# A change to a kernel

A Trainium2 kernel in raw Bass for eight cores. Each change is traced through the code before it is run; then its result is given, and at the end why.

## The inputs

From the reference program:

~~~python
kernel_name = 'mk_vit_tower_cls_d1_tok_img512_d41d87'
~~~

The reference program's inputs, by name, type and shape, before any split over the cores:

~~~text
x: float32 [16, 32, 32, 29]
cls_tok: float32 [1, 1, 512]
L0_tok_W: float32 [29, 512]
L0_attn_log_lambda: float32 [128]
L0_attn_B: float32 [128, 512]
L0_attn_C: float32 [512, 128]
L0_attn_log_dt: float32 []
L0_ffn_Wa: float32 [3, 160, 160]
L0_ffn_ba: float32 [3, 160]
L0_ffn_Ws: float32 [3, 160, 160]
L0_ffn_bs: float32 [3, 160]
~~~

## The kernel

This version passes the check below. Parts that the changes do not touch are left out, as marked.

~~~python
import math
from contextlib import ExitStack
import numpy as np
import concourse.bass as bass
from concourse import mybir
F32 = mybir.dt.float32
F32R = mybir.dt.float32r
BF16 = mybir.dt.bfloat16
I32 = mybir.dt.int32
ALU = mybir.AluOpType
ACT = mybir.ActivationFunctionType
AX = mybir.AxisListType
P = 128
# ... lines 14 to 17 left out
BLK = 32
NB = P // BLK
# ... lines 20 to 30 left out
KF = 64
MAGIC = 1.5 * 2.0 ** 23
C_IDENT, C_NTRI, C_SLOT, C_NIBW, C_HOT, C_VAR, C_ROW, C_END = np.cumsum(
    [0, P, P, SLOTS, FIELDS * NIB, NIB, 8, 1]).tolist()
F_MAIN, F_MAIN_REM, F_REM_MAIN, F_REM, F_W3, F_B3, F_END = np.cumsum([0, 2 * P, 2 * BLK, 2 * P, P, 3 * BLK, 1]).tolist()
# ... lines 36 to 42 left out
def constants(pe, batch):
    k = np.zeros((P, C_END), np.float32)
    i = np.arange(P)
    k[:, C_IDENT:C_NTRI] = np.eye(P)
    k[:, C_NTRI:C_SLOT] = -(i[:, None] >= i[None, :]).astype(np.float32)
# ... lines 48 to 51 left out
    k[:, C_VAR:C_ROW] = wide.var(axis=1).reshape(8, P).T
    k[:, C_ROW] = i < batch
    return k
def after(eng, sem, count):
    if count > 0:
        eng.wait_ge(sem, count)
def vit_layer(nc, x_rep, x_nat, bw, lam, consts, peT_in, pe, wc, cls, ffn, wf, out):
    BATCH, D = out.shape[0], out.shape[2]
    TOK = out.shape[1] - 1
    NS = P
    F = x_nat.shape[1]
    GT = GROUP
    TPG = GT // P
    TILES = TOK // P
    G = BATCH * TOK // GT
# ... lines 67 to 73 stand in the diff
    def tile0(g):
        return TPG * ((g - 1) // BATCH)
    def h_index(g, c):
        return c if g == 1 else 1 + TPG * (g - 1) + c
    more = []
# ... lines 79 to 84 left out
    with ctx:
        def sb(name, shape, dt=F32):
            return ctx.enter_context(nc.sbuf_tensor(name, shape, dt))
        def sem(name):
            return ctx.enter_context(nc.semaphore(name))
        BW = sb("BW", [P, DC, RG])
        W4T = sb("W4T", [P, DC, NB, BLK])
        lam_sb = sb("lam_sb", [P, 2 + NS + TILES])
        t_col = lam_sb[:, 2 + NS:]
        log_decay = sb("log_decay", [P, 2 + NS])
        k_sb = sb("k_sb", [P, C_END])
        ident = k_sb[:, C_IDENT:C_NTRI]
        slot_no, hot = k_sb[:, C_SLOT:C_NIBW], k_sb[:, C_HOT:C_VAR]
        nib_w = k_sb[:, C_NIBW:C_HOT]
        var_pe = k_sb[:, C_VAR:C_ROW]
        row_mask = k_sb[:, C_ROW:C_END]
        ntri_bf = sb("ntri_bf", [P, P], BF16)
        ones_bf = sb("ones_bf", [P, P], BF16)
        mean_ones = sb("mean_ones", [P, P])
        ones5 = sb("ones5", [P, TPG + 1])
        peT = sb("peT", [P, TILES, DC, P])
        pe_sb = sb("pe_sb", [P, TILES, D])
        BW2 = sb("BW2", [P, DC, RG])
        pe_u = sb("pe_u", [P, TILES, RG])
# ... lines 109 to 115 stand in the diff
        ratio = sb("ratio", [P, TOK])
        weight = sb("weight", [P, TILES, NS])
        cls_sb = sb("cls_sb", [P, D + DC])
        cls_st, cls_mv, cls_ve, cls_sd = (sb(n, [P, w]) for n, w in (("cls_st", 6), ("cls_mv", 2), ("cls_ve", 1), ("cls_sd", 1)))
        root_of_one = sb("root_of_one", [P, 1])
        cls_r = sb("cls_r", [P, 4])
        clsT = sb("clsT", [P, DC])
        carry_cls = sb("carry_cls", [P, 1])
        stateT_cls = sb("stateT_cls", [P, P])
        ffn_sb = sb("ffn_sb", [P, F_END])
        w2_main = ffn_sb[:, F_MAIN:F_MAIN_REM].rearrange("p (m k) -> p m k", m=2)
        w2_main_rem = ffn_sb[:, F_MAIN_REM:F_REM_MAIN].rearrange("p (m k) -> p m k", m=2)
        w2_rem_main = ffn_sb[:, F_REM_MAIN:F_REM].rearrange("p (m k) -> p m k", m=2)
        w2_rem = ffn_sb[:, F_REM:F_W3]
        w3 = ffn_sb[:, F_W3:F_B3].rearrange("p (k r) -> p k r", k=3)
        b3 = ffn_sb[0:3 * BLK, F_B3:F_END]
        wf_sb = sb("wf_sb", [KF, 8, P])
        w_feat = sb("w_feat", [KF, 8, P], F32R)
        xr = sb("xr", [P, G, GT])
        xT = sb("xT", [P, G, GT], F32R)
# ... lines 136 to 139 left out
        state_in = sb("state_in", [P, 2, TPG, NS])
# ... lines 141 to 168 left out
        y3 = sb("y3", [3 * BLK, SLOTS])
        y3m = sb("y3m", [SLOTS, 3, 3, 2])
        res, res_up, res_int = sb("res", [SLOTS, 3]), sb("res_up", [SLOTS, 2]), sb("res_int", [SLOTS, 2])
        delta = sb("delta", [SLOTS, DELTA + 1], BF16)
        bank = [ctx.enter_context(nc.psum_tensor(f"bank{n}", [P, 512], F32)) for n in range(8)]
        ps_scan = bank[2]
        ps_h = bank[3:5]
# ... lines 176 to 189 stand in the diff
            sem(n) for n in ("cls_step", "cls_root", "clsT_ready", "cls_state", "cls_ready"))
        pe_proj, pe_copied = sem("pe_proj"), sem("pe_copied")
        w_hi, w_split, wf_hi, wf_split, rows_zeroed, bf_ready = (
            sem(n) for n in ("w_hi", "w_split", "wf_hi", "wf_split", "rows_zeroed", "bf_ready"))
        first_hi, first_split, x_hi, x_split, u_ready, w_doubled = (
            sem(n) for n in ("first_hi", "first_split", "x_hi", "x_split", "u_ready", "w_doubled"))
        var_summed, var_shifted, ve1_ready, sd1_ready = (sem(n) for n in ("var_summed", "var_shifted", "ve1_ready", "sd1_ready"))
        root1 = [sem(f"root1_{n}") for n in range(4)]
        state_scaled, state_turned, stateT_ready = (sem(n) for n in ("state_scaled", "state_turned", "stateT_ready"))
        h_ready, h_added, h_centre, h_squared, ve2_ready, sd2_ready, scale_done, o_scaled = (
            sem(n) for n in ("h_ready", "h_added", "h_centre", "h_squared", "ve2_ready", "sd2_ready", "scale_done", "o_scaled"))
        root2 = [sem(f"root2_{n}") for n in range(4)]
        thr_step, thr_ready, marks_done, row_masked, both_done, masks_done, active_done, sum_done = (
            sem(n) for n in ("thr_step", "thr_ready", "marks_done", "row_masked", "both_done", "masks_done", "active_done", "sum_done"))
        hits_done, max_done, nib_done, op_step, op_done, op_hi, op_split, feat_done, rows_ready = (
            sem(n) for n in ("hits_done", "max_done", "nib_done", "op_step", "op_done", "op_hi", "op_split", "feat_done", "rows_ready"))
        slots_ready, slot_done, over_step, over_ready = (
            sem(n) for n in ("slots_ready", "slot_done", "over_step", "over_ready"))
        sel_ready, gather_ready, selT_ready, gather_copied, selT_copied = (
            sem(n) for n in ("sel_ready", "gather_ready", "selT_ready", "gather_copied", "selT_copied"))
        l1_ready, l1_rem_ready, relu1, relu1_rem, l2_ready, relu2 = (
            sem(n) for n in ("l1_ready", "l1_rem_ready", "relu1", "relu1_rem", "l2_ready", "relu2"))
        y3_parts, y3_biased, y3_ready = (sem(n) for n in ("y3_parts", "y3_biased", "y3_ready"))
        y3_masked, res_done, res_rounded, res_back, delta_ready, spread_ready, o_done = (
            sem(n) for n in ("y3_masked", "res_done", "res_rounded", "res_back", "delta_ready", "spread_ready", "o_done"))
        o_stored, o_restored = sem("o_stored"), sem("o_restored")
        block = ctx.enter_context(nc.Block())
# ... lines 217 to 223 stand in the diff
            first = 1 + P * tile0(g)
            return out[(g - 1) % BATCH, first:first + GT, :].rearrange("(c p) d -> p c d", p=P)
        @block.sync
        def _(sp):
            def load_x(part, groups):
                a, b = groups
                sp.dma_start(xr[:, a:b, :], x_rep[:, a * GT:b * GT].rearrange("p (g n) -> p g n", n=GT)
# ... lines 231 to 259 stand in the diff
                sp.dma_start(rows_of(g), o_sb[:, h_index(g, 0):h_index(g, TPG), :]).then_inc(o_stored, 16)
                if g == 1:
                    sp.dma_start(out[:, 0, :], o_sb[0:BATCH, TPG, :]).then_inc(o_stored, 16)
            sp.wait_ge(o_scaled, G)
            mine = slice(h_index(G, 0), h_index(G, TPG))
            for cols in (slice(0, OUT_LO), slice(RES_END, D)):
                sp.dma_start(rows_of(G)[:, :, cols], o_sb[:, mine, cols]).then_inc(o_stored, 16)
            sp.wait_ge(o_done, G)
            sp.dma_start(rows_of(G)[:, :, OUT_LO:RES_END], o_sb[:, mine, OUT_LO:RES_END]).then_inc(o_stored, 16)
            sp.wait_ge(o_stored, 16 * STORES)
            sp.wait_ge(over_ready, 1)
            again = sp.value_load(over_flag[0:1, 0:1], min_val=0, max_val=1)
            with sp.If(again > 0):
                sp.wait_ge(o_done, PASSES)
                for g in range(1, G + 1):
                    sp.dma_start(rows_of(g)[:, :, OUT_LO:RES_END],
                                 o_sb[:, h_index(g, 0):h_index(g, TPG), OUT_LO:RES_END]).then_inc(o_restored, 16)
                sp.dma_start(out[:, 0, :], o_sb[0:BATCH, TPG, :]).then_inc(o_restored, 16)
                sp.wait_ge(o_restored, 16 * (G + 1))
            sp.nop()
        @block.gpsimd
        def _(pool):
            g_ = nc.gpsimd
# ... lines 283 to 291 stand in the diff
                pool.wait_ge(ld_xr[min(g - 1, 2)], 16)
                g_.tensor_scalar(xT[:, g - 1, :], xr[:, g - 1, :], 1.0, None, ALU.mult).then_inc(x_hi, 1)
                pool.wait_ge(x_hi, g - 1)
                g_.tensor_tensor(xT[64:P, g - 1, :], xr[64:P, g - 1, :], xT[64:P, g - 1, :].bitcast(F32), ALU.subtract
                                 ).then_inc(x_split, 1)
                pool.wait_ge(x_split, g - 1)
            split_x(2)
            pool.wait_ge(ld_k, 16)
            g_.tensor_copy(ntri_bf[:, :], k_sb[:, C_NTRI:C_SLOT]).then_inc(bf_ready, 1)
            pool.wait_ge(bf_ready, 1)
            pool.wait_ge(wf_hi, 1)
            r = slice(BLK, KF)
            g_.tensor_tensor(w_feat[r, :, :], wf_sb[r, :, :], w_feat[r, :, :].bitcast(F32), ALU.subtract).then_inc(wf_split, 1)
            pool.wait_ge(wf_split, 1)
            for g in range(1, G + 1):
                if g + 2 <= G:
                    split_x(g + 2)
                nt, T, mine = tiles(g), slice(0, tiles(g)), own(g)
                pool.wait_ge(root2[3], g)
                g_.tensor_scalar(out_scale[:, mine], rs2[:, 3, T], 1.0, None, ALU.add)
                g_.tensor_tensor(out_bias[:, mine], h_neg[:, mine], rs2[:, 3, T], ALU.mult).then_inc(scale_done, 1)
                g_.tensor_tensor(op_c[:, T, :], h1[:, mine, X_OP:X_OP + 2], h_neg[:, mine].unsqueeze(2).to_broadcast([P, nt, 2]), ALU.add
                                 ).then_inc(op_step, 1)
                pool.wait_ge(op_step, g)
                g_.tensor_tensor(op_y[:, T, :], op_c[:, T, :], rs2[:, 3, T].unsqueeze(2).to_broadcast([P, nt, 2]), ALU.mult
# ... lines 317 to 319 left out
                g_.tensor_copy(feat[:, T, 4:8:2], op_y[:, T, :]).then_inc(op_hi, 1)
                pool.wait_ge(op_hi, g)
                g_.tensor_tensor(feat[:, T, 5:8:2], op_y[:, T, :], feat[:, T, 4:8:2].bitcast(F32), ALU.subtract).then_inc(op_split, 1)
                if g < G:
# ... lines 324 to 326 left out
                    for c in range(nt):
                        ins = g_.tensor_scalar(sel[:, g % 2, c, :], slot_no, slot_of[:, h_index(g, c):h_index(g, c) + 1], None, ALU.is_equal)
                    ins.then_inc(sel_ready, 1)
        @block.scalar
        def _(act):
            a = nc.scalar
            act.wait_ge(ld_lam, 16)
# ... lines 334 to 346 stand in the diff
            def sqrt1(g):
                act.wait_ge(ve1_ready, g)
                a.activation(sd1[:, :], ve1[:, :], ACT.Sqrt).then_inc(sd1_ready, 1)
            def sqrt2(g):
                act.wait_ge(ve2_ready, g)
                a.activation(sd2[:, 0:tiles(g)], ve2[:, 0:tiles(g)], ACT.Sqrt).then_inc(sd2_ready, 1)
            def square(g, c):
                i = h_index(g, c)
                act.wait_ge(h_added, i + 1)
                a.activation(o_sb[:, i, :], h1[:, i, :], ACT.Square, bias=h_sum[:, i:i + 1], scale=-float(D), accum_out=h_sq[:, i:i + 1]
# ... lines 357 to 364 left out
            def copy_gather(n, g):
                act.wait_ge(gather_ready, n)
                a.copy(featT[:, :], ps_c[0:KF, P:P + SLOTS])
                if tiles(g) > TPG:
                    after(act, spread_ready, n - 1)
                    a.copy(selT[:, TPG, :], ps_c[0:SLOTS, 3 * P:4 * P])
                after(act, y3_masked, n - 1)
                a.copy(slot_mask[:, :], ps_c[0:SLOTS, 2 * P:2 * P + 2]).then_inc(gather_copied, 1)
# ... lines 373 to 377 left out
            def copy_selT(n):
                act.wait_ge(selT_ready, n)
                after(act, spread_ready, n - 1)
                a.copy(selT[:, 0:TPG, :], ps_sel[0:SLOTS, :].rearrange("p (c t) -> p c t", t=P)).then_inc(selT_copied, 1)
            def hidden2(n):
                act.wait_ge(l2_ready, n)
                after(act, y3_parts, n - 1)
                a.activation(hid2[:, :, :], ps_hid[:, 0:3, :], ACT.Relu).then_inc(relu2, 1)
            def bias_y3(n):
                act.wait_ge(ld_ffn, 16)
# ... lines 388 to 404 stand in the diff
                g, e = s + 1, s + 2
                if s == 0:
                    square(g, 0)
# ... lines 408 to 416 stand in the diff
                elif s < G - 1:
                    square(g, 0)
                    sqrt1(e)
                    square(g, 1)
                    copy_gather(s, s)
# ... lines 422 to 429 left out
                elif s == G - 1:
# ... lines 431 to 453 left out
                    copy_selT(n)
                    hidden2(n)
                    bias_y3(n)
            act.nop()
        @block.vector
# ... lines 459 to 464 stand in the diff
            v.tensor_scalar(log_decay[:, :], lam_sb[:, 0:2 + NS], lam_sb[:, 1:2], -1.0, ALU.mult, ALU.mult).then_inc(ld_step, 1)
            v.tensor_scalar(rate[:, :], lam_sb[:, 0:1], lam_sb[:, 1:2], 0.0, ALU.mult, ALU.max).then_inc(ld_step, 1)
            dve.wait_ge(ld_step, 2)
            v.tensor_scalar(log_decay[:, :], log_decay[:, :], 0.0, None, ALU.min).then_inc(ld_step, 1)
            def clip(n):
                for c in range(TPG * n, TPG * (n + 1)):
                    ins = v.tensor_scalar(weight[:, c, :], log_decay[:, 2:2 + NS], t_col[:, c:c + 1], -30.0, ALU.mult, ALU.max)
                ins.then_inc(clip_done, 1)
            def clip_turned(n):
                cols = slice(GT * n, GT * (n + 1))
                v.tensor_scalar(ratio[:, cols], t_row[:, cols], log_decay[:, 0:1], 30.0, ALU.mult, ALU.add).then_inc(room_left, 1)
                dve.wait_ge(room_left, n + 1)
# ... lines 477 to 503 stand in the diff
                dve.wait_ge(cls_step, 1)
                v.bn_aggr(cls_mv[:, :], cls_st[:, :]).then_inc(cls_step, 1)
                dve.wait_ge(cls_step, 2)
                v.tensor_scalar(clsT[:, :], cls_sb[:, D:D + DC], cls_mv[:, 0:1], None, ALU.subtract).then_inc(clsT_ready, 1)
                v.tensor_scalar(cls_ve[:, :], cls_mv[:, 1:2], EPS, None, ALU.add).then_inc(cls_step, 1)
            def cls_norm(k):
# ... lines 510 to 512 left out
                elif k == 1:
                    dve.wait_ge(cls_step, 4)
                    v.tensor_tensor(cls_r[:, 1:2], cls_r[:, 0:1], cls_r[:, 0:1], ALU.mult).then_inc(cls_step, 1)
                elif k == 2:
                    dve.wait_ge(cls_step, 5)
                    v.scalar_tensor_tensor(cls_r[:, 2:3], cls_r[:, 1:2], -0.5, cls_ve[:, :], ALU.mult, ALU.mult).then_inc(cls_step, 1)
                else:
                    dve.wait_ge(cls_step, 6)
                    v.scalar_tensor_tensor(cls_r[:, 3:4], cls_r[:, 2:3], 1.5, cls_r[:, 0:1], ALU.add, ALU.mult).then_inc(cls_step, 1)
            def cls_carry():
                dve.wait_ge(cls_step, 7)
                dve.wait_ge(cls_state, 1)
                v.tensor_tensor(carry_cls[:, :], bank[7][:, 0:1], cls_r[:, 3:4], ALU.mult).then_inc(cls_step, 1)
                dve.wait_ge(cls_step, 8)
                v.tensor_copy(stateT_cls[:, :], carry_cls[:, 0:1].to_broadcast([P, P])).then_inc(cls_ready, 1)
            def u_var(g):
                dve.wait_ge(u_ready, g)
                dve.wait_ge(ld_xn[min(g - 1, 2)], 16)
                for c in range(TPG):
                    ins = v.scalar_tensor_tensor(q_prod[:, c, :], u_tile(c)[:, NS:NS + F], 1.0 / D, x_in[:, g - 1, c, :],
                                                 ALU.mult, ALU.mult, accum_out=q_sum[:, c:c + 1])
                ins.then_inc(var_summed, 1)
            def u_var_pe(g):
                t0 = tile0(g)
                dve.wait_ge(var_summed, g)
                v.tensor_tensor(ve1[:, :], q_sum[:, :], var_pe[:, t0:t0 + TPG], ALU.add).then_inc(var_shifted, 1)
            def u_var_eps(g):
                dve.wait_ge(var_shifted, g)
                v.tensor_scalar(ve1[:, :], ve1[:, :], 0.0, EPS, ALU.max, ALU.add).then_inc(ve1_ready, 1)
            def newton(k, sems, n, t, sd, ve, nt):
# ... lines 543 to 546 left out
                elif k == 1:
                    ins = v.tensor_tensor(t[:, 1, 0:nt], t[:, 0, 0:nt], t[:, 0, 0:nt], ALU.mult)
                elif k == 2:
                    ins = v.scalar_tensor_tensor(t[:, 2, 0:nt], t[:, 1, 0:nt], -0.5, ve, ALU.mult, ALU.mult)
                else:
                    ins = v.scalar_tensor_tensor(t[:, 3, 0:nt], t[:, 2, 0:nt], 1.5, t[:, 0, 0:nt], ALU.add, ALU.mult)
# ... lines 553 to 563 left out
            def u_scale(g, c):
# ... lines 565 to 567 left out
                ins = v.scalar_tensor_tensor(state_in[:, g % 2, c, :], u_tile(c)[:, 0:NS], rs1[:, 3, c:c + 1],
                                             weight[:, tile0(g) + c, :], ALU.mult, ALU.mult)
                ins.then_inc(state_scaled, 1)
            def recur(g, part):
                cols = slice(part * GT // 2, (part + 1) * GT // 2)
# ... lines 573 to 577 left out
                elif tile0(g):
# ... lines 579 to 584 left out
                v.tensor_tensor_scan(stateT[:, g % 2, cols], ratio[:, first + cols.start:first + cols.stop], ps_scan[:, cols],
                                     start, ALU.mult, ALU.add).then_inc(stateT_ready, 1)
            def h_add(g, c):
                i = h_index(g, c)
                dve.wait_ge(h_ready, i + 1)
                base = pe_sb[:, tile0(g) + c, :] if c < TPG else cls_sb[:, 0:D]
                if c < TPG:
                    dve.wait_ge(ld_pe[(tile0(g) + c) // 2], 16)
                v.scalar_tensor_tensor(h1[:, i, :], ps_h[i % 2][:, :], 1.0, base, ALU.mult, ALU.add,
                                       accum_out=h_sum[:, i:i + 1]).then_inc(h_added, 1)
            def h_eps(g):
                dve.wait_ge(h_squared, h_index(g, tiles(g) - 1) + 1)
                v.tensor_scalar(ve2[:, 0:tiles(g)], h_sq[:, own(g)], 1.0 / D ** 3, EPS, ALU.mult, ALU.add).then_inc(ve2_ready, 1)
                v.tensor_scalar(h_neg[:, own(g)], h_sum[:, own(g)], -1.0 / D, None, ALU.mult).then_inc(h_centre, 1)
            def h_norm(g):
                T, mine = slice(0, tiles(g)), own(g)
                dve.wait_ge(root2[3], g)
                dve.wait_ge(h_centre, g)
                v.scalar_tensor_tensor(thr[:, T], ve2[:, T], HALF, rs2[:, 3, T], ALU.mult, ALU.mult).then_inc(thr_step, 1)
                dve.wait_ge(thr_step, g)
                v.tensor_tensor(thr[:, T], thr[:, T], h_neg[:, mine], ALU.subtract).then_inc(thr_ready, 1)
            def mark_active(g):
                nt, T, mine = tiles(g), slice(0, tiles(g)), own(g)
                dve.wait_ge(thr_ready, g)
                v.tensor_tensor(marks[:, T, :], h1[:, mine, 0:3], thr[:, T].unsqueeze(2).to_broadcast([P, nt, 3]), ALU.is_gt
                                ).then_inc(marks_done, 1)
                for c in range(nt):
                    ins = v.scalar_tensor_tensor(first_hit[:, c, :], h1[:, h_index(g, c), ALU_LO:ALU_LO + FIELDS * NIB],
                                                 thr[:, c:c + 1], nib_w, ALU.is_gt, ALU.mult)
                    if c == 0:
                        dve.wait_ge(marks_done, g)
                        if nt > TPG:
                            v.tensor_tensor(marks[:, TPG, :], marks[:, TPG, :], row_mask.to_broadcast([P, 3]), ALU.mult
                                            ).then_inc(row_masked, 1)
                            dve.wait_ge(row_masked, 1)
                        v.tensor_tensor(both[:, T, :], marks[:, T, 1:3], marks[:, T, 0:1].to_broadcast([P, nt, 2]), ALU.mult
                                        ).then_inc(both_done, 1)
                    elif c == 1:
# ... lines 623 to 625 left out
                    elif c == 2:
                        dve.wait_ge(masks_done, g)
                        after(dve, slots_ready, g - 1)
                        v.tensor_tensor(active[:, T], masks[:, mine, 0].bitcast(F32), masks[:, mine, 1].bitcast(F32), ALU.add
# ... lines 630 to 632 left out
                v.tensor_tensor_scan(active_sum[:, T], ones5[:, T], active[:, T], 0.0, ALU.mult, ALU.add).then_inc(sum_done, 1)
            def features(g, k):
                nt, T, mine = tiles(g), slice(0, tiles(g)), own(g)
                if k == 0:
                    dve.wait_ge(hits_done, g)
                    v.reduce_max(hit_max[:, T, :], first_hit[:, T, :].rearrange("p c (f k) -> p c f k", f=FIELDS), axis=AX.X
                                 ).then_inc(max_done, 1)
                elif k == 1:
                    dve.wait_ge(max_done, g)
                    v.tensor_scalar(hit_pos[:, T, :], hit_max[:, T, :], -1.0, float(NIB), ALU.mult, ALU.add).then_inc(nib_done, 1)
                elif k == 2:
                    dve.wait_ge(nib_done, g)
                    v.scalar_tensor_tensor(feat[:, T, 0:4], hit_max[:, T, :], 0.0, hit_pos[:, T, :], ALU.is_gt, ALU.mult
                                           ).then_inc(feat_done, 1)
                else:
# ... lines 648 to 650 left out
                    for m in range(2):
                        ins = v.tensor_tensor(
                            feat_rows[:, mine, 0:KF].rearrange("p c (d f) -> p c d f", d=2)[:, :, :, NFEAT * m:NFEAT * (m + 1)],
                            feat[:, T, :].bitcast(F32).unsqueeze(2).to_broadcast([P, nt, 2, NFEAT]),
                            masks[:, mine, m:m + 1].bitcast(F32).unsqueeze(3).to_broadcast([P, nt, 2, NFEAT]), ALU.mult)
                    ins.then_inc(rows_ready, 1)
            def number_slots(g):
                nt, T = tiles(g), slice(0, tiles(g))
                dve.wait_ge(slots_ready, g)
                v.scalar_tensor_tensor(slot_of[:, own(g)], active[:, T], SLOT_BASE, ps_sel[:, 0:nt], ALU.mult, ALU.add
                                       ).then_inc(slot_done, 1)
                v.tensor_scalar(over[:, g - 1:g], ps_sel[:, 8:9], float(SLOTS), None, ALU.is_gt).then_inc(over_step, 1)
# ... lines 663 to 670 left out
            def result(n, k):
                if k == 0:
                    dve.wait_ge(y3_ready, n)
                    dve.wait_ge(gather_copied, n)
                    v.tensor_tensor(y3m[:, :, :, :].rearrange("p o k m -> p k o m"),
                                    ps_c[0:SLOTS, 0:3 * BLK].rearrange("p (k r) -> p k r", k=3)[:, :, 0:6].rearrange("p k (o m) -> p k o m", m=2),
                                    slot_mask[:, :].unsqueeze(1).unsqueeze(1).to_broadcast([SLOTS, 3, 3, 2]), ALU.mult).then_inc(y3_masked, 1)
                elif k == 1:
                    dve.wait_ge(y3_masked, n)
                    v.reduce_sum(res[:, :], y3m[:, :, :, :].rearrange("p o k m -> p o (k m)"), axis=AX.X).then_inc(res_done, 1)
                elif k == 2:
                    dve.wait_ge(res_done, n)
                    v.tensor_scalar(res_up[:, :], res[:, 0:2], 0.0, MAGIC, ALU.max, ALU.add).then_inc(res_rounded, 1)
                elif k == 3:
                    dve.wait_ge(res_rounded, n)
                    v.tensor_scalar(res_int[:, :], res_up[:, :], -MAGIC, float(NIB - 1), ALU.add, ALU.min).then_inc(res_back, 1)
                    after(dve, spread_ready, n - 1)
                    v.tensor_scalar(delta[:, 2 * NIB:DELTA], res[:, 2:3], HALF, HALF, ALU.is_gt, ALU.mult)
                else:
                    dve.wait_ge(res_back, n)
                    v.tensor_tensor(delta[:, 0:2 * NIB].rearrange("p (o k) -> p o k", o=2),
                                    hot[0:SLOTS, :].unsqueeze(1).to_broadcast([SLOTS, 2, NIB]),
                                    res_int[:, :].unsqueeze(2).to_broadcast([SLOTS, 2, NIB]), ALU.is_equal).then_inc(delta_ready, 1)
            def add_result(n, g):
                nt = tiles(g)
                dve.wait_ge(spread_ready, n)
                dve.wait_ge(o_scaled, g)
                cols = o_sb[:, own(g), OUT_LO:OUT_LO + DELTA]
                v.scalar_tensor_tensor(cols, ps_c[:, 0:nt * DELTA].rearrange("p (c k) -> p c k", k=DELTA), 2.0, cols,
                                       ALU.mult, ALU.add).then_inc(o_done, 1)
            cls_mean()
# ... lines 702 to 709 stand in the diff
            u_var_eps(1)
            for k in range(4):
                newton1(k, 1)
                cls_norm(k)
            dve.wait_ge(weight_ready, 1)
            u_scale(1, 0)
            cls_carry()
# ... lines 717 to 723 stand in the diff
            h_add(1, 0)
            h_add(1, 1)
            u_var(2)
            u_var_pe(2)
            u_var_eps(2)
            for s in range(G + 1):
# ... lines 730 to 761 left out
                elif s < G - 1:
# ... lines 763 to 800 left out
                elif s == G - 1:
# ... lines 802 to 832 left out
                if g == G:
                    dve.wait_ge(over_step, G)
                    v.reduce_max(over_any[:, :], over[:, :], axis=AX.X).then_inc(over_step, 1)
# ... lines 836 to 839 left out
            with dve.If(again > 0):
                dve.wait_ge(o_stored, 16 * STORES)
                for n, g, j in more:
                    v.tensor_scalar(slot_more[:, 0:tiles(g)], slot_of[:, own(g)], float(-SLOTS * j), None, ALU.add
# ... lines 844 to 849 left out
            v.memset(over_any[:, :], 0.0)
        @block.tensor
        def _(pe_):
            t = nc.tensor
            pe_.wait_ge(ones_ready, 1)
# ... lines 855 to 867 stand in the diff
                ins.then_inc(pe_proj, 1)
# ... lines 869 to 877 stand in the diff
                pe_.wait_ge(pe_copied, tile0(g) + c + 1)
                t.matmul(u_tile(c), ident, pe_u[:, tile0(g) + c, :], start=True, stop=False)
                ins = t.matmul(u_tile(c), xT[:, g - 1, c * P:(c + 1) * P], r_x[:, :], start=False, stop=True)
                if c == TPG - 1:
                    ins.then_inc(u_ready, 1)
            def scan(g):
                after(pe_, stateT_ready, 2 * (g - 1))
                for c in range(TPG):
                    pe_.wait_ge(state_scaled, TPG * (g - 1) + c + 1)
                    t.transpose(ps_scan[:, c * P:(c + 1) * P], state_in[:, g % 2, c, :], ident).then_inc(state_turned, 1)
            def hidden(g, c):
                i = h_index(g, c)
                if c < TPG:
                    pe_.wait_ge(stateT_ready, 2 * (g - 1) + 2 * c // TPG + 1)
                after(pe_, h_added, i - 1)
                if c < TPG:
                    t.matmul(ps_h[i % 2][:, :], xT[:, g - 1, c * P:(c + 1) * P], w_x[:, :], start=True, stop=False)
                    t.matmul(ps_h[i % 2][:, :], stateT[:, g % 2, c * P:(c + 1) * P], CT, start=False, stop=True
                             ).then_inc(h_ready, 1)
                else:
                    pe_.wait_ge(cls_ready, 1)
                    t.matmul(ps_h[i % 2][:, :], stateT_cls[:, :], CT, start=True, stop=True).then_inc(h_ready, 1)
            def keep_busy(n):
                pe_.wait_ge(h_added, h_index(G, TPG) - 1)
                for _ in range(n):
                    t.matmul(ps_h[h_index(G, TPG) % 2][:, :], xT[:, G - 1, 0:P], w_x[:, :], start=True, stop=True)
# ... lines 904 to 911 left out
            def gather(n, g):
# ... lines 913 to 919 left out
                if nt > TPG:
                    t.transpose(ps_c[0:SLOTS, 3 * P:4 * P], sel[:, n % 2, TPG, :].bitcast(F32), ident)
# ... lines 922 to 925 left out
            def turn_selection(n, g):
                after(pe_, selT_copied, n - 1)
                for c in range(TPG):
                    ins = t.transpose(ps_sel[0:SLOTS, c * P:(c + 1) * P], sel[:, n % 2, c, :].bitcast(F32), ident)
# ... lines 930 to 937 left out
            def layer2(n):
# ... lines 939 to 950 left out
                for k in range(4):
                    ins = t.matmul(ps_hid[BLK * k:BLK * (k + 1), 2, :], w2_main_rem[:, k % 2, :], hid1[:, k, :],
                                   start=False, stop=True)
                ins.then_inc(l2_ready, 1)
            def layer3(n):
                pe_.wait_ge(relu2, n)
                for k in range(3):
                    ins = t.matmul(ps_c[BLK * k:BLK * (k + 1), 0:SLOTS], w3[:, k, :], hid2[:, k, :], start=True, stop=True)
                ins.then_inc(y3_parts, 1)
            def turn_result(n):
                pe_.wait_ge(y3_biased, n)
                t.transpose(ps_c[0:SLOTS, 0:3 * BLK], y3[:, :], ident[0:3 * BLK, 0:3 * BLK]).then_inc(y3_ready, 1)
            def spread(n, g):
                pe_.wait_ge(delta_ready, n)
                pe_.wait_ge(selT_copied, n)
# ... lines 966 to 991 stand in the diff
            hidden(1, 1)
            embed(2, 2)
            embed(2, 3)
            hidden(1, 2)
            hidden(1, 3)
            for s in range(G + 1):
                g, e = s + 1, s + 2
                if s == 1:
                    pe_.wait_ge(wf_split, 1)
                    pe_.wait_ge(wf_hi, 1)
# ... lines 1002 to 1011 stand in the diff
                    hidden(e, 1)
                    hidden(e, 2)
                    hidden(e, 3)
                elif s < G - 1:
                    gather(s, s)
# ... lines 1017 to 1020 left out
                    hidden(e, 0)
                    layer3(s)
                    if e < G:
                        for c in range(TPG):
                            embed(e + 1, c)
                    count(g)
                    turn_result(s)
                    hidden(e, 1)
                    hidden(e, 2)
                    spread(s, s)
                    hidden(e, 3)
                elif s == G - 1:
# ... lines 1033 to 1063 left out
def ffn_layout(Wa, ba, Ws, bs):
    pipes = ((Wa, ba), (Ws, bs))
    w = np.zeros((P, F_END), np.float32)
    wf = np.zeros((2, BLK, 8, P), np.float32)
    main, main_rem = np.zeros((P, 2, P), np.float32), np.zeros((P, 2, BLK), np.float32)
    rem_main, rem = np.zeros((P, 2, P), np.float32), np.zeros((P, P), np.float32)
    w3 = np.zeros((P, 3, BLK), np.float32)
    for m, (wm, bm) in enumerate(pipes):
        main[:, m, :] = wm[1, 0:P, 0:P].T
        main_rem[:, m, :] = wm[1, P:, 0:P].T
        for q in range(2):
            k = 2 * q + m
            r = slice(BLK * k, BLK * (k + 1))
            rem_main[r, q, :] = wm[1, 0:P, P:].T
            rem[r, r] = wm[1, P:, P:].T
            for chunk, cols, rows in ((k, slice(0, P), slice(0, P)), (4, r, slice(P, P + BLK))):
                for d in range(2):
                    f = wf[d, NFEAT * m:NFEAT * (m + 1), chunk, cols]
# ... lines 1082 to 1085 left out
            for d in range(2):
                wf[d, NFEAT * m + 8, 5 + q, :] = bm[1, 0:P]
                wf[d, NFEAT * m + 8, 7, r] = bm[1, P:]
        for o, row, q in ((0, RESULT, 0), (1, RESULT, 1), (2, RESULT + 1, 1)):
            r = slice(BLK * (2 * q + m), BLK * (2 * q + m + 1))
# ... lines 1091 to 1095 left out
    return w, wf.reshape(2 * BLK, 8, P)
def kernel(x, cls_tok, L0_tok_W, L0_attn_log_lambda, L0_attn_B, L0_attn_C, L0_attn_log_dt,
# ... lines 1098 to 1104 left out
    W, B, C = np.asarray(L0_tok_W), np.asarray(L0_attn_B), np.asarray(L0_attn_C)
    cls_row = np.asarray(cls_tok).reshape(-1)
    D, NS = W.shape[1], B.shape[0]
    DC = D // P
    def chunks(a):
        return a.T.reshape(DC, P, -1).transpose(1, 0, 2)
    W_pad = np.zeros((BLK, D), np.float32)
    W_pad[:feats] = W
    lam = np.zeros((P, 2 + NS + tok // P), np.float32)
    lam[:, 0] = np.asarray(L0_attn_log_lambda)
    lam[:, 1] = np.asarray(L0_attn_log_dt)
    lam[:, 2:2 + NS] = np.asarray(L0_attn_log_lambda)[None, :]
    lam[:, 2 + NS:] = 1 + np.arange(tok).reshape(-1, P).T
    pe = position_table(tok, D)
    pe_centred = (pe.astype(np.float64) - pe.astype(np.float64).mean(axis=1, keepdims=True)).astype(np.float32)
    ffn, wf = ffn_layout(*(np.asarray(a) for a in (L0_ffn_Wa, L0_ffn_ba, L0_ffn_Ws, L0_ffn_bs)))
    shared = {
        "bw": np.concatenate([chunks(B), chunks(W_pad)], axis=2),
        "lam": lam,
        "consts": constants(pe, share),
        "peT": pe_centred.reshape(tok // P, P, DC, P).transpose(3, 0, 2, 1),
        "pe": pe,
        "wc": np.concatenate([np.tile(W_pad, (NB, 1)), C.T], axis=1),
        "cls": np.concatenate([np.tile(cls_row[None, :], (P, 1)), cls_row.reshape(DC, P).T], axis=1),
        "ffn": ffn,
        "wf": wf,
# ... lines 1131 to 1133 left out
    for c in range(CORES):
        x_nat = x[c * share:(c + 1) * share].reshape(share, -1, GROUP, feats).transpose(1, 0, 2, 3)
        x_nat = np.ascontiguousarray(x_nat).reshape(share * tok, feats)
        x_pad = np.zeros((BLK, share * tok), np.float32)
        x_pad[:feats] = x_nat.T
        maps.append(dict(x_rep=np.tile(x_pad, (NB, 1)), x_nat=x_nat, **shared))
    names = ("x_rep", "x_nat", "bw", "lam", "consts", "peT", "pe", "wc", "cls", "ffn", "wf")
# ... lines 1141 to 1144 left out
    return np.concatenate([r.results[c]["out"] for c in range(CORES)], axis=0)
~~~

## The check

Each version is built for the chip and then run in the instruction-level simulator with its race detector on. The run must end, and the outputs must be finite and agree with the reference within bounds. A version can fail by a data race, a semaphore race, a deadlock, NaN or inf, wrong values, a read of memory that it has not written, or a refusal by the build. The simulator fills memory that was never written with NaN and refuses most reads of bytes that still belong to an earlier tile.

## Change 1, to the kernel above

~~~diff
--- before.py
+++ after.py
@@ -67,7 +67,7 @@
     HALVES = TILES // TPG
     DC = D // P
     RG = NS + BLK
-    WARM, WARM_MORE = 7, 3
+    WARM, WARM_MORE, WARM_ON = 7, 3, 14
     assert D == 512 and F <= BLK - 1 and TILES == 2 * TPG
     def tiles(g):
         return TPG + 1 if g == 1 else TPG
@@ -109,7 +109,8 @@
         wc_sb = sb("wc_sb", [P, 2 * D])
         W4, CT = wc_sb[:, 0:D], wc_sb[:, D:2 * D]
         w_x = sb("w_x", [P, D], F32R)
-        w_mean = sb("w_mean", [P, BLK])
+        col_mean = sb("col_mean", [P, RG])
+        lo_rows = sb("lo_rows", [P, 1])
         r_x = sb("r_x", [P, RG], F32R)
         rate = sb("rate", [P, 1])
         t_row = sb("t_row", [P, TOK])
@@ -176,14 +177,14 @@
         ps_hid = bank[5][:, 0:4 * SLOTS].rearrange("p (k n) -> p k n", k=4)
         ps_c = bank[6]
         ps_sel = bank[7]
-        ld_bw, ld_lam, ld_k, ld_wc, ld_cls, ld_ffn, ld_wf = (
-            sem(n) for n in ("ld_bw", "ld_lam", "ld_k", "ld_wc", "ld_cls", "ld_ffn", "ld_wf"))
-        ld_peT = [sem(f"ld_peT{n}") for n in range(TILES // 2)]
+        ld_bw, ld_lam, ld_ident, ld_k, ld_wc, ld_cls, ld_ffn, ld_wf = (
+            sem(n) for n in ("ld_bw", "ld_lam", "ld_ident", "ld_k", "ld_wc", "ld_cls", "ld_ffn", "ld_wf"))
+        peT_turned, peT_copied = sem("peT_turned"), sem("peT_copied")
         ld_pe = [sem(f"ld_pe{n}") for n in range(TILES // 2)]
         ld_xr = [sem(f"ld_xr{n}") for n in range(3)]
         ld_xn = [sem(f"ld_xn{n}") for n in range(3)]
-        ones_ready, w_mean_ready, w_mean_sum, w_centred, r_ready, r_part, r_split = (
-            sem(n) for n in ("ones_ready", "w_mean_ready", "w_mean_sum", "w_centred", "r_ready", "r_part", "r_split"))
+        ones_ready, mean_ready, mean_copied, w_centred, b_centred, r_ready, r_part, r_split = (
+            sem(n) for n in ("ones_ready", "mean_ready", "mean_copied", "w_centred", "b_centred", "r_ready", "r_part", "r_split"))
         lam_exp, ld_step, clip_done, decay_exp, weight_ready, t_ready, room_left = (
             sem(n) for n in ("lam_exp", "ld_step", "clip_done", "decay_exp", "weight_ready", "t_ready", "room_left"))
         cls_step, cls_root, clsT_ready, cls_state, cls_ready = (
@@ -217,7 +218,9 @@
         def u_tile(c):
             return bank[0][:, c * RG:(c + 1) * RG] if c < TPG - 1 else bank[1][:, 0:RG]
         def ps_pe(k):
-            return bank[(3 if k < TPG else 5) + k % 2][:, 0:RG]
+            return (bank[3 + k % 2] if k < TPG else bank[5])[:, 0:RG]
+        def ps_turn(k):
+            return bank[7] if (k % 2 == 0) == (k >= TPG) else bank[2 if k < TPG else 6]
         def own(g):
             return slice(h_index(g, 0), h_index(g, 0) + tiles(g))
         def rows_of(g):
@@ -231,29 +234,24 @@
                              ).then_inc(ld_xr[part], 16)
                 sp.dma_start(x_in[:, a:b, :, :],
                              x_nat[a * GT:b * GT, :].rearrange("(g c p) f -> p g c f", p=P, c=TPG)).then_inc(ld_xn[part], 16)
-            def load_peT(n):
-                sp.dma_start(peT[:, 2 * n:2 * n + 2, :, :], peT_in[:, 2 * n:2 * n + 2, :, :]).then_inc(ld_peT[n], 16)
             def load_pe(n):
                 sp.dma_start(pe_sb[:, 2 * n:2 * n + 2, :],
                              pe[2 * P * n:2 * P * (n + 1), :].rearrange("(c p) d -> p c d", p=P)).then_inc(ld_pe[n], 16)
             sp.dma_start(lam_sb[:, :], lam).then_inc(ld_lam, 16)
             sp.dma_start(BW[:, :, :], bw).then_inc(ld_bw, 16)
-            load_peT(0)
+            sp.dma_start(k_sb[:, C_IDENT:C_NTRI], consts[:, C_IDENT:C_NTRI]).then_inc(ld_ident, 16)
+            load_pe(0)
             sp.dma_start(xr[:, 0, :], x_rep[:, 0:GT]).then_inc(ld_xr[0], 16)
-            load_peT(1)
-            sp.dma_start(k_sb[:, :], consts).then_inc(ld_k, 16)
+            load_pe(1)
+            sp.dma_start(k_sb[:, C_NTRI:C_END], consts[:, C_NTRI:C_END]).then_inc(ld_k, 16)
             sp.dma_start(x_in[:, 0, :, :], x_nat[0:GT, :].rearrange("(c p) f -> p c f", p=P)).then_inc(ld_xn[0], 16)
             sp.dma_start(cls_sb[:, :], cls).then_inc(ld_cls, 16)
             sp.dma_start(wc_sb[:, :], wc).then_inc(ld_wc, 16)
-            load_pe(0)
             load_x(1, (1, 2))
-            load_peT(2)
-            load_pe(1)
-            sp.dma_start(wf_sb[:, :, :], wf).then_inc(ld_wf, 16)
-            load_peT(3)
-            sp.dma_start(ffn_sb[:, :], ffn).then_inc(ld_ffn, 16)
             load_pe(2)
             load_pe(3)
+            sp.dma_start(wf_sb[:, :, :], wf).then_inc(ld_wf, 16)
+            sp.dma_start(ffn_sb[:, :], ffn).then_inc(ld_ffn, 16)
             load_x(2, (2, G))
             for g in range(1, G):
                 sp.wait_ge(o_done, g)
@@ -283,9 +281,11 @@
             g_.iota(t_row[:, :], pattern=[[1, TOK]], base=0, channel_multiplier=0,
                     allow_small_or_imprecise_dtypes=True).then_inc(t_ready, 1)
             g_.memset(ones_bf[:, :], 1.0)
-            pool.wait_ge(ld_bw, 16)
-            g_.tensor_copy(BW2[:, :, 0:NS], BW[:, :, 0:NS])
-            g_.tensor_scalar(BW2[:, :, NS:RG], BW[:, :, NS:RG], 2.0, None, ALU.mult).then_inc(w_doubled, 1)
+            pool.wait_ge(mean_copied, 1)
+            g_.tensor_tensor(BW2[:, :, 0:NS], BW[:, :, 0:NS], col_mean[:, 0:NS].unsqueeze(1).to_broadcast([P, DC, NS]), ALU.subtract
+                             ).then_inc(b_centred, 1)
+            pool.wait_ge(w_centred, 1)
+            g_.tensor_scalar(BW2[:, :, NS:RG], W4T[:, :, 0, :], 2.0, None, ALU.mult).then_inc(w_doubled, 1)
             g_.memset(feat_rows[:, :, :].bitcast(F32), 0.0).then_inc(rows_zeroed, 1)
             pool.wait_ge(rows_zeroed, 1)
             def split_x(g):
@@ -334,13 +334,14 @@
             a.activation(lam_sb[:, 0:2 + NS], lam_sb[:, 0:2 + NS], ACT.Exp).then_inc(lam_exp, 1)
             for n in range(HALVES):
                 mine = slice(TPG * n, TPG * (n + 1))
-                act.wait_ge(clip_done, 2 * n + 1)
+                act.wait_ge(clip_done, n + 1)
                 a.activation(weight[:, mine, :], weight[:, mine, :], ACT.Exp).then_inc(decay_exp, 1)
-                act.wait_ge(clip_done, 2 * n + 2)
+            for n in range(HALVES):
+                act.wait_ge(clip_done, HALVES + n + 1)
                 a.activation(ratio[:, GT * n:GT * (n + 1)], ratio[:, GT * n:GT * (n + 1)], ACT.Exp, scale=-1.0).then_inc(decay_exp, 1)
-                if n == 0:
-                    act.wait_ge(ld_xr[0], 16)
-                    a.copy(xT[:, 0, :], xr[:, 0, :]).then_inc(first_hi, 1)
+            def copy_turned(k):
+                act.wait_ge(peT_turned, k + 1)
+                a.copy(peT[:, k, :, :], ps_turn(k)[:, :].rearrange("p (c t) -> p c t", c=DC)).then_inc(peT_copied, 1)
             def copy_pe(k):
                 act.wait_ge(pe_proj, k + 1)
                 a.copy(pe_u[:, k, :], ps_pe(k)).then_inc(pe_copied, 1)
@@ -388,17 +389,21 @@
                 act.wait_ge(y3_parts, n)
                 after(act, y3_ready, n - 1)
                 a.activation(y3[:, :], ps_c[0:3 * BLK, 0:SLOTS], ACT.Identity, bias=b3).then_inc(y3_biased, 1)
+            copy_turned(0)
+            act.wait_ge(ld_xr[0], 16)
+            a.copy(xT[:, 0, :], xr[:, 0, :]).then_inc(first_hi, 1)
+            copy_turned(1)
             copy_pe(0)
+            copy_turned(2)
             copy_pe(1)
+            copy_turned(3)
+            copy_pe(2)
+            copy_pe(3)
             act.wait_ge(ones_ready, 1)
             a.activation(root_of_one[:, :], mean_ones[:, 0:1], ACT.Sqrt)
-            copy_pe(2)
             act.wait_ge(cls_step, 3)
             a.activation(cls_sd[:, :], cls_ve[:, :], ACT.Sqrt).then_inc(cls_root, 1)
-            copy_pe(3)
             sqrt1(1)
-            for k in range(TPG, TPG + 2):
-                copy_pe(k)
             act.wait_ge(ld_wf, 16)
             a.copy(w_feat[:, :, :], wf_sb[:, :, :]).then_inc(wf_hi, 1)
             for s in range(G + 1):
@@ -408,9 +413,15 @@
                     sqrt1(e)
                     square(g, 1)
                     square(g, 2)
+                    copy_turned(TPG)
                     square(g, 3)
+                    copy_turned(TPG + 1)
+                    copy_pe(TPG)
                     square(g, TPG)
                     sqrt2(g)
+                    copy_turned(TPG + 2)
+                    copy_pe(TPG + 1)
+                    copy_turned(TPG + 3)
                     copy_pe(TPG + 2)
                     copy_pe(TPG + 3)
                     scale_out(g, range(tiles(g)))
@@ -459,6 +470,9 @@
         def _(dve):
             v = nc.vector
             v.memset(mean_ones[:, :], 1.0 / D).then_inc(ones_ready, 1)
+            v.memset(lo_rows[:, :], 0.0)
+            for r in (slice(BLK, 2 * BLK), slice(3 * BLK, P)):
+                v.memset(lo_rows[r, :], -1.0)
             v.memset(ones5[:, :], 1.0)
             v.memset(feat[:, :, NFEAT - 1:NFEAT].bitcast(F32), 1.0)
             dve.wait_ge(lam_exp, 1)
@@ -477,27 +491,24 @@
                 v.tensor_scalar(ratio[:, cols], ratio[:, cols], rate[:, 0:1], 0.0, ALU.min, ALU.max).then_inc(clip_done, 1)
             dve.wait_ge(ld_step, 3)
             clip(0)
-            dve.wait_ge(w_mean_ready, 1)
-            v.reduce_sum(w_mean[:, :], bank[6][:, 0:DC * BLK].rearrange("p (c f) -> p f c", c=DC), axis=AX.X).then_inc(w_mean_sum, 1)
-            dve.wait_ge(w_mean_sum, 1)
-            v.tensor_tensor(W4T[:, :, :, :], BW[:, :, NS:RG].unsqueeze(2).to_broadcast([P, DC, NB, BLK]),
-                            w_mean[:, :].unsqueeze(1).unsqueeze(1).to_broadcast([P, DC, NB, BLK]), ALU.subtract
-                            ).then_inc(w_centred, 1)
+            clip(1)
             dve.wait_ge(t_ready, 1)
             clip_turned(0)
-            clip(1)
+            dve.wait_ge(mean_ready, 1)
+            v.tensor_copy(col_mean[:, :], bank[6][:, 0:RG]).then_inc(mean_copied, 1)
+            dve.wait_ge(mean_copied, 1)
+            v.tensor_tensor(W4T[:, :, :, :], BW[:, :, NS:RG].unsqueeze(2).to_broadcast([P, DC, NB, BLK]),
+                            col_mean[:, NS:RG].unsqueeze(1).unsqueeze(1).to_broadcast([P, DC, NB, BLK]), ALU.subtract
+                            ).then_inc(w_centred, 1)
             clip_turned(1)
+            dve.wait_ge(decay_exp, 2)
+            v.tensor_scalar(weight[:, :, :], weight[:, :, :], 1e6, 1.0, ALU.mult, ALU.min).then_inc(weight_ready, 1)
             dve.wait_ge(first_hi, 1)
             v.tensor_tensor(xT[64:P, 0, :], xr[64:P, 0, :], xT[64:P, 0, :].bitcast(F32), ALU.subtract).then_inc(first_split, 1)
-            dve.wait_ge(decay_exp, 1)
-            v.tensor_scalar(weight[:, 0:TPG, :], weight[:, 0:TPG, :], 1e6, 1.0, ALU.mult, ALU.min).then_inc(weight_ready, 1)
             dve.wait_ge(r_ready, 1)
             v.tensor_copy(r_x[:, :], bank[5][:, 0:RG]).then_inc(r_part, 1)
             dve.wait_ge(r_part, 1)
-            for r in (slice(BLK, 2 * BLK), slice(3 * BLK, P)):
-                v.tensor_tensor(r_x[r, :], bank[5][r, 0:RG], r_x[r, :].bitcast(F32), ALU.subtract).then_inc(r_split, 1)
-            dve.wait_ge(decay_exp, 3)
-            v.tensor_scalar(weight[:, TPG:TILES, :], weight[:, TPG:TILES, :], 1e6, 1.0, ALU.mult, ALU.min).then_inc(weight_ready, 1)
+            v.scalar_tensor_tensor(r_x[:, :], r_x[:, :].bitcast(F32), lo_rows[:, 0:1], bank[5][:, 0:RG], ALU.mult, ALU.add).then_inc(r_split, 1)
             def cls_mean():
                 dve.wait_ge(ld_cls, 16)
                 v.bn_stats(cls_st[:, :], cls_sb[:, 0:D]).then_inc(cls_step, 1)
@@ -702,8 +713,7 @@
             dve.wait_ge(ld_wc, 16)
             v.tensor_copy(w_x[:, :], W4).then_inc(w_hi, 1)
             dve.wait_ge(w_hi, 1)
-            for r in (slice(BLK, 2 * BLK), slice(3 * BLK, P)):
-                v.tensor_tensor(w_x[r, :], W4[r, :], w_x[r, :].bitcast(F32), ALU.subtract).then_inc(w_split, 1)
+            v.scalar_tensor_tensor(w_x[:, :], w_x[:, :].bitcast(F32), lo_rows[:, 0:1], W4, ALU.mult, ALU.add).then_inc(w_split, 1)
             dve.wait_ge(ld_k, 16)
             u_var(1)
             u_var_pe(1)
@@ -717,7 +727,6 @@
             for c in range(1, TPG):
                 u_scale(1, c)
             dve.wait_ge(decay_exp, 4)
-            dve.wait_ge(weight_ready, 2)
             dve.wait_ge(cls_ready, 1)
             recur(1, 0)
             recur(1, 1)
@@ -855,13 +864,26 @@
             for _ in range(WARM):
                 t.matmul(bank[7][:, 0:P], mean_ones[:, :], mean_ones[:, :], start=True, stop=True)
             pe_.wait_ge(ld_bw, 16)
-            t.matmul(bank[6][:, 0:DC * BLK], mean_ones[:, :], BW[:, :, NS:RG], start=True, stop=True).then_inc(w_mean_ready, 1)
+            for c in range(DC):
+                ins = t.matmul(bank[6][:, 0:RG], mean_ones[:, :], BW[:, c, :], start=(c == 0), stop=(c == DC - 1))
+            ins.then_inc(mean_ready, 1)
             for _ in range(WARM_MORE):
                 t.matmul(bank[7][:, 0:P], mean_ones[:, :], mean_ones[:, :], start=True, stop=True)
+            def turn_pe(k):
+                pe_.wait_ge(ld_ident, 16)
+                pe_.wait_ge(ld_pe[k // 2], 16)
+                if k % TPG >= 2:
+                    pe_.wait_ge(peT_copied, k - 1)
+                for c in range(DC):
+                    ins = t.transpose(ps_turn(k)[:, c * P:(c + 1) * P], pe_sb[:, k, c * P:(c + 1) * P], ident)
+                ins.then_inc(peT_turned, 1)
             def project_pe(k):
                 pe_.wait_ge(w_doubled, 1)
-                pe_.wait_ge(ld_peT[k // 2], 16)
-                if k % TPG >= 2:
+                pe_.wait_ge(b_centred, 1)
+                pe_.wait_ge(peT_copied, k + 1)
+                if k > TPG:
+                    pe_.wait_ge(pe_copied, k)
+                elif k % TPG >= 2:
                     pe_.wait_ge(pe_copied, k - 1)
                 for c in range(DC):
                     ins = t.matmul(ps_pe(k), peT[:, k, c, :], BW2[:, c, :], start=(c == 0), stop=(c == DC - 1))
@@ -869,9 +891,9 @@
             def embed(g, c):
                 if c == 0:
                     if g == 1:
-                        pe_.wait_ge(ld_k, 16)
+                        pe_.wait_ge(ld_ident, 16)
                         pe_.wait_ge(first_split, 1)
-                        pe_.wait_ge(r_split, 2)
+                        pe_.wait_ge(r_split, 1)
                     else:
                         pe_.wait_ge(x_split, g - 1)
                         pe_.wait_ge(state_scaled, TPG * (g - 1))
@@ -966,26 +988,31 @@
                 for c in range(tiles(g)):
                     ins = t.matmul(ps_c[:, c * DELTA:(c + 1) * DELTA], selT[:, c, :], delta[:, 0:DELTA], start=True, stop=True)
                 ins.then_inc(spread_ready, 1)
+            turn_pe(0)
             pe_.wait_ge(w_centred, 1)
             for c in range(DC):
                 ins = t.matmul(bank[5][:, 0:RG], W4T[:, c, :, :].rearrange("p n f -> p (n f)"), BW[:, c, :],
                                start=(c == 0), stop=(c == DC - 1))
             ins.then_inc(r_ready, 1)
+            turn_pe(1)
             project_pe(0)
+            turn_pe(2)
             project_pe(1)
-            for c in range(2):
-                embed(1, c)
-                project_pe(2 + c)
+            turn_pe(3)
+            embed(1, 0)
+            project_pe(2)
+            embed(1, 1)
+            project_pe(3)
             embed(1, 2)
             embed(1, 3)
             pe_.wait_ge(clsT_ready, 1)
             for c in range(DC):
                 ins = t.matmul(bank[7][:, 0:1], BW[:, c, 0:NS], clsT[:, c:c + 1], start=(c == 0), stop=(c == DC - 1))
             ins.then_inc(cls_state, 1)
-            project_pe(TPG)
-            project_pe(TPG + 1)
+            for _ in range(WARM_ON):
+                t.matmul(bank[6][:, 0:P], mean_ones[:, :], mean_ones[:, :], start=True, stop=True)
             scan(1)
-            pe_.wait_ge(w_split, 2)
+            pe_.wait_ge(w_split, 1)
             embed(2, 0)
             embed(2, 1)
             hidden(1, 0)
@@ -1002,10 +1029,16 @@
                     pe_.wait_ge(ld_ffn, 16)
                 if s == 0:
                     hidden(g, TPG)
+                    turn_pe(TPG)
+                    turn_pe(TPG + 1)
                     scan(e)
+                    project_pe(TPG)
+                    turn_pe(TPG + 2)
+                    hidden(e, 0)
+                    project_pe(TPG + 1)
+                    turn_pe(TPG + 3)
                     project_pe(TPG + 2)
                     project_pe(TPG + 3)
-                    hidden(e, 0)
                     for c in range(TPG):
                         embed(e + 1, c)
                     count(g)
~~~

### Trace

1. The hunks, in order.
- Constants: `WARM_ON = 14`.
- SBUF: `w_mean` goes; `col_mean` [P, RG] and `lo_rows` [P, 1] arrive.
- Semaphores: four `ld_peT`, `w_mean_ready`, `w_mean_sum` go; `ld_ident`, `peT_turned`, `peT_copied`, `mean_ready`, `mean_copied`, `b_centred` arrive. Net zero.
- `ps_pe`: banks 3/4 for k<4, bank 5 for k>=4. `ps_turn` is new.
- Sync: peT loads removed, `k_sb` load split in two, pe loads moved forward.
- Pool: `BW2` built from centred data.
- Scalar: Exp order, `copy_turned`, new copy order in the prologue and at s==0.
- Vector: `lo_rows` memsets, clip order, `col_mean`, one-instruction splits, a single `weight_ready`.
- Tensor: accumulated mean, `turn_pe`, new waits, `WARM_ON`, new order at s==0.

2. Banks of `ps_turn`. For k=0 the test is True == False, giving bank 2; k=1 gives False == False, bank 7; k=2 bank 2; k=3 bank 7. For k=4 True == True gives bank 7; k=5 bank 6; k=6 bank 7; k=7 bank 6. Each turn writes 4×128 fp32 = 2048 bytes, one whole bank.

3. Does a turn overwrite a bank that ScalarE still reads? k=2 waits `peT_copied` >= 1, so copy 0 has left bank 2. k=3 waits 2, k=6 waits 5 (copy 4 left bank 7), k=7 waits 6 (copy 5 left bank 6). k=0, 1, 4, 5 have no such wait and need earlier users checked. Bank 2 at k=0 has no earlier printed user. Bank 7 at k=1 held only warm-up matmuls, in order on TensorE.

4. Bank 7 at k=4: copy 3 was waited for by `project_pe(3)` (`peT_copied` >= 4). The class state `bank[7][:, 0:1]` is read by `cls_carry`, whose next instruction follows `dve.wait_ge(cls_step, 8)` and raises `cls_ready`. `hidden(g, TPG)` waits for `cls_ready` and stands before `turn_pe(TPG)`. The class matmul itself also follows `project_pe(3)`. Ordered on both sides.

5. Bank 6: the mean is read by `v.tensor_copy(col_mean...)`. `WARM_ON` writes bank 6 later. Who orders them? `project_pe` waits `b_centred`, raised by Pool after `mean_copied`; `project_pe(0)` precedes the warm matmuls. `turn_pe(5)` then follows on the same engine. After it, `project_pe(TPG + 3)` waits `peT_copied` >= 8, so later gathers and counts in banks 6 and 7 find all copies finished.

6. Bank 2 with `scan(1)`: the last ScalarE read is copy 2, and `project_pe(2)` waited for 3 copies. Banks 3/4: `project_pe(2)` waits `pe_copied` >= 1, `project_pe(3)` waits 2; `hidden(1, 0)` follows `embed(1, 3)`, which waits `pe_copied` >= 4.

7. Bank 5: `project_pe(4)` has no copy wait. Its predecessor is r, read twice by VectorE; `embed(1, 0)` waits `r_split` >= 1, raised by the second reader. Then k=5 waits `pe_copied` 5, k=6 waits 6, k=7 waits 7, each covering the preceding tile. The later first-layer lines are left out; any use of gathered features from `copy_gather` comes after `copy_pe(7)` in ScalarE's FIFO.

8. Exp counts. `clip(0)`, `clip(1)` give `clip_done` 1, 2; `clip_turned` gives 3, 4. ScalarE waits 1, 2, then HALVES+1 = 3 and 4. `decay_exp` 2 therefore means both weight halves, so the single clamp over `weight[:, :, :]` is ordered and `weight_ready` 1 covers it. `recur(1, 0)` still waits `decay_exp` 4.

9. Prologue cycle? VectorE stops at `mean_ready`, which needs only TensorE, `ld_bw` and `ones_ready`, raised earlier by VectorE itself. `t_ready` is raised by Pool before its `mean_copied` wait. ScalarE's fourth Exp needs `clip_turned(1)`, which precedes VectorE's `decay_exp` and `first_hi` waits. `turn_pe(0)` needs two loads only. Then copy 0, `first_hi`, turn 1, copy 1, project 0, copy_pe 0, turn 2, copy 2, project 1, copy_pe 1, turn 3, copy 3, project 2, project 3 alternate consistently. `embed(1, 0)` needs `r_split`, reached after `first_split` and `r_ready`; none depends on the embed. `sqrt1(1)` needs u from `embed(1, 3)`, after `copy_pe(3)`. No cycle.

10. Cycle at s==0? ScalarE places `copy_pe(TPG)` before `square(g, TPG)`. `project_pe(4)` follows `scan(2)`, which waits `state_scaled` up to 8, from `u_scale(2, c)` on VectorE. `h_eps(1)` on VectorE waits `h_squared` 5, hence `square(1, 4)`. If VectorE issued `h_eps(1)` before finishing `u_scale(2, ...)`, there would be a cycle. Its s==0 order is left out. The printed facts allow the good order: `u_var_eps(2)` is finished before the loop and `sqrt1(e)` is ScalarE's second item. This stays open.

11. The rest of s==0: `hidden(2, 0)` waits `h_added` 4 and `stateT_ready` 3; the latter comes from `recur(2, 0)`. ScalarE's `sqrt2(1)` stands before `copy_turned(6)` and `copy_pe(5)`, so the norm chain does not wait for projections 5 to 7. `copy_turned(4)` needs only `hidden(1, 4)`, which needs `h_added` 3 and `cls_ready`, and the load under `ld_pe[2]`, for which `turn_pe(4)` waits.

12. `lo_rows`: zeros over 128 partitions, then -1.0 on 32–63 and 96–127, without a wait. Is that overwrite ordered? The Trainium skill's Vector engine page models an instruction whose output starts in another quadrant than the last as held until every earlier one has finished; starts go 0, 1, 3, so both later memsets are held. The reader follows `dve.wait_ge(r_part, 1)`, raised by a later instruction of the same FIFO. Whether the race detector objects to such a write pair is not stated, a small residue.

13. Split arithmetic. High rows: hi·0 + r, rounded to F32R on write. Low rows: -hi + r, the old remainder. The operands are one PSUM tensor, one SBUF tensor and a [P, 1] scalar; the PSUM page allows one PSUM tensor input. `w_x` does the same from SBUF, all starting at partition 0. Waiters now ask `r_split` 1 and `w_split` 1, matching one increment each.

14. Mathematics of the projection. `mean_ones` = 1/D, accumulated over the DC = 4 chunks, puts each column's mean on every partition. Raw pe times (B − column mean) equals centred pe times B, and `W4T[:, :, 0, :]` is already centred, so doubling it matches the old 2·W part. Turned layout: `peT[d, k, c, t]`, d = c·128 + p, agreeing with `chunks`. Pool reads SBUF only, `BW` transitively after `ld_bw`.

15. Split constants: `ident` is awaited under `ld_ident` by `turn_pe` and `embed`; the other columns remain under `ld_k`, awaited by VectorE and Pool. `pe_sb` is read under `ld_pe[k // 2]`, indices 0 to 3. SBUF grows by about half a KiB per partition.

16. Weighing: every printed bank reuse and count closes. The riskiest new access is the turn into bank 7 at k=4 over the class state, closed by `pe_.wait_ge(cls_ready, 1)` in `hidden(g, TPG)`. The residues are the unseen VectorE order at s==0 (deadlock) and, smaller, the memset pair. Neither is shown to fail, so a pass is forecast.

Verdict before the run: it passes the check (chance of passing: 80 in 100).

### Result

The version failed with a data race.

~~~text
RaceCondition: Single-core race (core 0)
WRITE(lo_rows) without proper synchronization with prior op WRITE(lo_rows) which is DVE instruction #2, but this WRITE is only synchronized with DVE instructions through #0.
Prior Instruction I-871 : DVE Memset out=[dt.float32@lo_rows_set:[[1, 128], [1, 1]]] mode=Const constant=0 
Current Instruction I-872 : DVE Memset out=[dt.float32@lo_rows_set+32:[[1, 32], [1, 1]]] mode=Const constant=3212836864 
~~~

## Trying a fix

Step 12 found this pair: I-872 puts -1.0 over `lo_rows` partitions 32–63, inside what DVE instruction #2 (I-871) zeroed, while synchronized only through #0. Queue order and the modelled hold do not satisfy the detector. Partitions 96–127 repeat the slip. Disjoint writes remove both overlaps without another semaphore.

~~~diff
--- before.py
+++ after.py
@@ -471,7 +471,6 @@
             v = nc.vector
             v.memset(mean_ones[:, :], 1.0 / D).then_inc(ones_ready, 1)
-            v.memset(lo_rows[:, :], 0.0)
-            for r in (slice(BLK, 2 * BLK), slice(3 * BLK, P)):
-                v.memset(lo_rows[r, :], -1.0)
+            for k in range(NB):
+                v.memset(lo_rows[BLK * k:BLK * (k + 1), :], 0.0 - k % 2)
             v.memset(ones5[:, :], 1.0)
             v.memset(feat[:, :, NFEAT - 1:NFEAT].bitcast(F32), 1.0)
~~~

The four memsets cover all 128 partitions once, with 0.0, -1.0, 0.0, -1.0, so no write overlaps another. The first reader follows the wait on `r_part`, raised by a later VectorE instruction, so all four precede it. No semaphore count or space total changes. The remaining risk is a fault hidden by this early stop, chiefly the left-out VectorE order at s == 0 or a bank reuse, which keeps the chance below certainty. Chance of passing: 83 in 100.

The patched version passed the check.

The run confirms that four disjoint memsets remove the race, and that no other fault in this version trips the check; it was not run on a chip. The patch cures the fault and gives up no wait, overlap or part of the change, at the price of one more memset. Another mend was on the writers' side: a semaphore increment on the zero fill and a wait for it before the -1.0 writes. That mend was not run.

## Why change 1 failed

The deciding rule comes from the message: for two overlapping writes on one VectorE queue the detector counts waits, not queue order. Before the change no `lo_rows` existed; the low rows were picked by slicing the split itself, behind waits such as `dve.wait_ge(r_part, 1)`.

On a chip, the Vector page's model holds an instruction whose output starts in a different quadrant from the previous output until earlier ones finish. The starts 0, 32, 96 all differ, so by that model likely only the checker objects.

The trace in hindsight. Step 12 went wrong. It reached the exact pair, "then -1.0 on 32–63 and 96–127, without a wait", and closed it with the held-instruction model, a statement about chip timing. It then set the detector aside as "a small residue", although the check runs with the race detector on.

The printed code gave a hint of this: around same-engine dependences the kernel places explicit waits, such as `dve.wait_ge(r_part, 1)` between two VectorE instructions on `r_x`, and `dve.wait_ge(w_hi, 1)` on `w_x`. The two `lo_rows` writes overlap and have none.

The step's reader argument, through `dve.wait_ge(r_part, 1)`, was sound, and the patched version keeps it; but it orders the reads after the writes and puts no wait between the writes. Step 16 wrongly ranked the unseen s==0 order above this pair. The patched version keeps that order and passes, so the suspected deadlock of step 10 was no fault.

To carry over. When a change adds a fill followed by a partial overwrite of the same buffer on one VectorE queue, look for a semaphore wait between the two writes or for disjoint ranges; the quadrant hold on the chip does not satisfy the race detector.
